# A change to a kernel

A Trainium2 kernel in raw Bass. Each change is traced through the code before it is run; then its result is given, and at the end why.

## The inputs

From the reference program:

~~~python
kernel_name = 'mk_gnn_resnorm_d1_gnn_r64_a62aba'
_drawn_inputs = setup_inputs
def setup_inputs(seed: int=0):
    np.random.seed(seed)
    _w = jnp.asarray
    def _rec_inputs():
        import jax
        import jax.numpy as jnp
        _gk = jax.random.key(seed)
        x = -0.0003713 + 1 * jax.random.normal(jax.random.fold_in(_gk, 1), (100000, 128), jnp.float32)
        src = jax.random.randint(jax.random.fold_in(_gk, 2), (50000,), 0, 100000, jnp.int32)
        dst = jnp.minimum((100000 * jax.random.uniform(jax.random.fold_in(_gk, 3), (50000,)) ** 2.0).astype(jnp.int32), 99999)
        _o = jnp.argsort(dst, stable=True)
        src = src[_o]
        dst = dst[_o]
        edge_attr_64 = 0.000155561 + 1.00019 * jax.random.normal(jax.random.fold_in(_gk, 11), (50000, 64), jnp.float32)
        return (x, src, dst, edge_attr_64)
    x, src, dst, edge_attr_64 = _rec_inputs()
    def _L0_gnn_setup():
        import jax, jax.numpy as jnp
        import numpy as np
        N, E, D, ED = (100000, 9375, 128, 64)
        RMS_EPS = 1.1920929e-07
        DEG_POWER = 0.5
        key = jax.random.key(seed)
        ks = jax.random.split(key, 12)
        s = 0.05
        return {'x': jax.random.normal(ks[0], (N, D), jnp.float32), 'edge_index': jax.random.randint(ks[1], (2, E), 0, N, jnp.int32), 'edge_attr': jax.random.normal(ks[2], (E, ED), jnp.float32), 'W1n': jax.random.normal(ks[3], (D, D), jnp.float32) * s, 'b1n': jnp.zeros((D,), jnp.float32), 'W2n': jax.random.normal(ks[4], (D, D), jnp.float32) * s, 'b2n': jnp.zeros((D,), jnp.float32), 'W1e': jax.random.normal(ks[5], (ED, D), jnp.float32) * s, 'b1e': jnp.zeros((D,), jnp.float32), 'W2e': jax.random.normal(ks[6], (D, D), jnp.float32) * s, 'b2e': jnp.zeros((D,), jnp.float32), 'gin_eps': jnp.float32(0.0), 'rms_w': jnp.ones((D,), jnp.float32)}
    _L0_gnn_all = _L0_gnn_setup()
    _L0_gnn_in = {k: v for k, v in _L0_gnn_all.items() if k in ('W1n', 'b1n', 'W2n', 'b2n', 'W1e', 'b1e', 'W2e', 'b2e', 'gin_eps', 'rms_w')}
    del _L0_gnn_all
    return {'x': x, 'src': src, 'dst': dst, 'edge_attr_64': edge_attr_64, 'L0_gnn_W1n': _L0_gnn_in['W1n'], 'L0_gnn_b1n': _L0_gnn_in['b1n'], 'L0_gnn_W2n': _L0_gnn_in['W2n'], 'L0_gnn_b2n': _L0_gnn_in['b2n'], 'L0_gnn_W1e': _L0_gnn_in['W1e'], 'L0_gnn_b1e': _L0_gnn_in['b1e'], 'L0_gnn_W2e': _L0_gnn_in['W2e'], 'L0_gnn_b2e': _L0_gnn_in['b2e'], 'L0_gnn_gin_eps': _L0_gnn_in['gin_eps'], 'L0_gnn_rms_w': _L0_gnn_in['rms_w']}
def setup_inputs(seed=0):
    import zlib
    import numpy as np
    out = dict(_drawn_inputs(seed))
    spreads = {'L0_gnn_b1n': (0.0, 0.413),
     'L0_gnn_b2n': (0.0, 0.1),
     'L0_gnn_b1e': (0.0, 2.0),
     'L0_gnn_b2e': (0.0, 2.0),
     'L0_gnn_rms_w': (1.0, 0.2)}
    factors = {'edge_attr_64': 6.833, 'L0_gnn_W1e': 6.826, 'L0_gnn_W2e': 5.415}
    for name, (base, spread) in spreads.items():
        noise = np.random.default_rng([zlib.crc32(name.encode()), seed]).standard_normal(out[name].shape)
        drawn = base * np.exp(spread * noise) if base else spread * noise
        out[name] = jnp.asarray(drawn.astype(out[name].dtype))
    for name, factor in factors.items():
        out[name] = (out[name] * factor).astype(out[name].dtype)
    return out
~~~

## The kernel

This version passes the check below. Parts that the changes do not touch are left out, as marked.

~~~python
import concourse.bass as bass
from concourse import mybir
from contextlib import ExitStack
class Count:
    def __init__(self, i, per, base, first=1, last=2):
        self.i, self.per, self.base, self.first, self.last = i, per, base, first, last
    def __add__(self, k):
        return Count(self.i, self.per, self.base + k, self.first, self.last)
    def __sub__(self, k):
        return Count(self.i, self.per, self.base - k, self.first, self.last)
    def __mul__(self, k):
        return Count(self.i, self.per * k, self.base * k, self.first, self.last)
# ... lines 13 to 15 left out
    def below(self, limit):
        lo, hi = self.per * self.first + self.base, self.per * (self.last - 1) + self.base
        assert hi < limit or lo >= limit
        return hi < limit
    def value(self):
        return self.i * self.per + self.base if self.base >= 0 else self.i * self.per - -self.base
def build(nc, x, src, dst, edge_attr, W1n, b1n, W2n, b2n, W1e, b1e, W2e, b2e, gin_eps, rms_w, out):
# ... lines 23 to 28 left out
    P = 128
    N, D = x.shape
    E, ED = edge_attr.shape
# ... lines 32 to 34 left out
    TB = 4
    W = TB * P
    G = 7
    T = -(-E // (P * G * 2 * TB)) * G * 2 * TB
    TG = T // G
    SEG = P * TG
    BATCHES = T // TB
    GB = TG // TB
# ... lines 43 to 47 left out
    XS = 34
# ... lines 49 to 51 left out
    CHUNK = 14
    STAGES = 3
    CHUNKS = T // CHUNK
# ... lines 55 to 61 stand in the diff
    LOW = 2 * P
# ... lines 63 to 69 stand in the diff
    HIGHS = -(-N // KEYS)
    DIGIT = 2048
    CANDS = -(-E // DIGIT)
    COLS = HIGHS + CANDS
    assert COLS <= W // 2 and 2 * HIGH <= HIGHS * KCH and HIGH <= W and DIGIT * CANDS < 65504
    assert E < 65504 and (N + P) * 2 < 2 ** 24
# ... lines 76 to 78 left out
    SPB = BN // TB
    BROWS = BN * P
    BLOCKS = -(-N // BROWS)
    LASTC = (N - (BLOCKS - 1) * BROWS) // P
    assert 0 < LASTC < BN and NREM
    STEPS = SPB * BLOCKS
    XR, AR = 4, 4
    RR, ZR = 4, 16
# ... lines 87 to 94 stand in the diff
    spill_d = nc.dram_tensor("sums_scratch", (P, T, D), f32)
    with ExitStack() as ctx:
        def sb(name, shape, dt=f32):
            return ctx.enter_context(nc.sbuf_tensor(name, shape, dt))
        def sem(name):
            return ctx.enter_context(nc.semaphore(name))
        def sems(name, n):
            return [sem(f"{name}{i}") for i in range(n)]
        ident = sb("ident", [P, P])
# ... lines 104 to 124 left out
        bias = sb("bias", [P, 2, TB, D], bf16)
# ... lines 126 to 131 left out
        def sb(name, shape, dt=f32):
            return counting.enter_context(nc.sbuf_tensor(name, shape, dt))
        hi_i = sb("hi_i", [P, T], i32)
        lo_i = sb("lo_i", [P, T], i32)
        src_key_i = sb("src_key_i", [P, T], i32)
        src_top_i = sb("src_top_i", [P, T], i32)
        counting.close()
        listing = ctx.enter_context(ExitStack())
        def sb(name, shape, dt=f32):
            return listing.enter_context(nc.sbuf_tensor(name, shape, dt))
# ... lines 142 to 144 left out
        def sb(name, shape, dt=f32):
            return ctx.enter_context(nc.sbuf_tensor(name, shape, dt))
        staged = sb("staged", [P, STAGES, CHUNK, D])
        persistent, early = ctx, ctx.enter_context(ExitStack())
        def sb(name, shape, dt=f32):
            return early.enter_context(nc.sbuf_tensor(name, shape, dt))
        xs = sb("xs", [P, XS, TB, D])
        zeros = sb("zeros", [P, BN, D])
        dst_x = sb("dst_x", [P, G, TG + 2], i32)
        dst_hi = sb("dst_hi", [P, T])
        dst_step = sb("dst_step", [P, T])
        dst_low = sb("dst_low", [P, BATCHES])
        src_key = sb("src_key", [P, T])
        gidx_i = sb("gidx_i", [P, G, TG], i32)
        dst_f = sb("dst_f", [P, G, TG + 2])
        high_b = sb("high_b", [BATCHES, W], f16)
# ... lines 161 to 172 left out
        src_x = sb("src_x", [P, T], i32)
        src_top = sb("src_top", [P, T])
        cont = sb("cont", [P, T])
        length = sb("length", [P, T])
        deg = sb("deg", [P, DR, TB])
        root = sb("root", [P, 2, TB])
        ds = sb("ds", [P, 2, TB])
        digits = sb("digits", [P, KCH, COLS], f16)
        ea = sb("ea", [P, ER, 2 * TB, ED])
        highq = sb("highq", [P, ER, 2 * W], f16)
        stepping = early.enter_context(ExitStack())
        def sb(name, shape, dt=f32):
            return stepping.enter_context(nc.sbuf_tensor(name, shape, dt))
        steps = sb("steps", [P, CS, TB, LOW], f16)
        stepping.close()
        def sb(name, shape, dt=f32):
            return early.enter_context(nc.sbuf_tensor(name, shape, dt))
        picks = sb("picks", [P, 2, KCH, W], f16)
        summing = early.enter_context(ExitStack())
        def sb(name, shape, dt=f32):
            return summing.enter_context(nc.sbuf_tensor(name, shape, dt))
        oh_hi = sb("oh_hi", [P, CS, TB, HIGH], f16)
        cnt = sb("cnt", [P, 2, HIGH])
        cnt_i = sb("cnt_i", [P, 2, HIGH], i32)
        digit_i = sb("digit_i", [P, 2, HIGH], i32)
        change = sb("change", [P, P])
        corner = sb("corner", [P, 2, P])
        ones_f = sb("ones_f", [P, P])
# ... lines 201 to 205 left out
        cand_new = sb("cand_new", [P, CANDS])
        cand_own = sb("cand_own", [P, CANDS])
        cand_len = sb("cand_len", [P, CANDS])
        cand_len_i = sb("cand_len_i", [P, CANDS], i32)
        cand_low_i = sb("cand_low_i", [P, CANDS], i32)
        summing.close()
        def sb(name, shape, dt=f32):
            return early.enter_context(nc.sbuf_tensor(name, shape, dt))
        sums = sb("sums", [P, SUMP, 2 * TB, D])
        picked = sb("picked", [P, TB, COLS], f16)
        weights = sb("weights", [P, 2, TB, D])
        eaT = sb("eaT", [ED, 2, W])
        he = sb("he", [P, 2, W])
        msg = sb("msg", [P, 2, TB, D])
        early.close()
        def sb(name, shape, dt=f32):
            return persistent.enter_context(nc.sbuf_tensor(name, shape, dt))
        xn = sb("xn", [P, XR, BN, D])
# ... lines 224 to 244 left out
        ps = [ctx.enter_context(nc.psum_tensor(f"bank{i}", [P, 512], f32)) for i in range(8)]
        src_padded = sem("src_padded")
        dst_padded = sem("dst_padded")
        src_first = sem("src_first")
        src_rest = sem("src_rest")
        dst_in = sem("dst_in")
# ... lines 251 to 253 left out
        wts_in = sem("wts_in")
        bias_in = sem("bias_in")
        consts = sem("consts")
        ident_s = sem("ident_s")
# ... lines 258 to 262 left out
        dst_set = sem("dst_set")
        dst_cols = sem("dst_cols")
        src_parts = sem("src_parts")
        src_cols = sem("src_cols")
        high_turned = sem("high_turned")
        high_ready = sem("high_ready")
        high_out = sem("high_out")
        high_hot = sem("high_hot")
        steps_ready = sem("steps_ready")
        counted = sem("counted")
        cnt_ready = sem("cnt_ready")
        cnt_turned = sem("cnt_turned")
        digits_ready = sem("digits_ready")
        cand_in = sem("cand_in")
        cand_found = sem("cand_found")
        cand_summed = sem("cand_summed")
# ... lines 279 to 283 left out
        xs_in = sems("xs_in", XS)
# ... lines 285 to 294 left out
        eaT_done = sem("eaT_done")
        eaT_ready = sem("eaT_ready")
# ... lines 297 to 308 left out
        xn_in = sems("xn_in", XR)
# ... lines 310 to 321 left out
        xsc_ready = sem("xsc_ready")
# ... lines 323 to 332 left out
        fin_ready = sem("fin_ready")
# ... lines 334 to 340 left out
        def at(n):
            return n.value() if isinstance(n, Count) else n
        def need(eng, s, value):
            if isinstance(value, Count):
                assert value.per * value.first + value.base > 0
            if not (isinstance(value, int) and value <= 0):
                eng.wait_ge(s, at(value))
        def apart(eng, passed):
            eng.sem_inc(passed, 1)
        def run(eng, total, unroll, step, tail=0, peel=0):
            rounds = total // unroll - peel
            for n in range(unroll):
                step(n, n % unroll)
            with eng.Fori(1, rounds) as i:
                for u in range(unroll):
# ... lines 356 to 364 stand in the diff
            def looped(lo, hi):
# ... lines 366 to 383 stand in the diff
            if not isinstance(n, int) or n < STEPS + 4:
                return [(n - lag, u - lag)] if live(n - lag, STEPS) else []
            def reached(i):
                return min(STEPS + 4 - lag + 2 * (i - STEPS - 4), i - near)
            return [(m, m) for m in range(reached(n), min(reached(n + 1), STEPS))]
# ... lines 389 to 398 left out
        WEIGHTS = 8
# ... lines 400 to 402 left out
        DST_DMAS = G + 2
# ... lines 404 to 415 left out
        def store_step(eng, B, o, k):
            c, w = k * TB, min(TB, LASTC - k * TB)
            eng.wait_ge(fin_dve, SPB + k + 1)
            eng.wait_ge(fin_last, B * SPB + min(k + 1, SPB - 1))
            eng.dma_start(block_rows(out, B)[:, c:c + w, :], on[:, o, c:c + w, :]).then_inc(out_sent[o], 16)
        @block.sync
        def _(sp):
            def src_rows(lo, hi, s, n, landed):
                sp.dma_start(src_x[lo:hi, s * TG:s * TG + n],
                             bass.AP(src.tensor, (G - 1 - s) * SEG + lo * TG, [[TG, hi - lo], [1, n]])).then_inc(landed, 16)
            src_rows(0, ROWS, 0, TG, src_first)
            sp.wait_ge(src_padded, 1)
            src_rows(ROWS, FULL_P, 0, TG, src_first)
            src_rows(FULL_P, FULL_P + 1, 0, LAST_T, src_first)
# ... lines 430 to 435 stand in the diff
                    need(sp, agg_zeroed[k % ZERO_AHEAD], 16 * (k // ZERO_AHEAD))
                    sp.dma_start(ag_zero[:, c:c + w, :], zeros[:, 0:w, :]).then_inc(agg_zeroed[k % ZERO_AHEAD], 16)
            zero(0, 2)
            for o, i in ((w1e[:, :], W1e), (w2e[:, :], W2e), (w1n[:, :], W1n), (w2n[:, :], W2n),
# ... lines 440 to 443 left out
                sp.dma_start(o, i).then_inc(wts_in, 16)
# ... lines 445 to 451 left out
            sp.wait_ge(high_ready, 1)
            sp.dma_start(key_d[:].rearrange("(b c) -> b c", c=W), high_b[:, :]).then_inc(high_out, 16)
# ... lines 454 to 459 left out
            def edge_loads(q):
                s, first, v = q * 2 // GB, q * 2 * TB % TG, pair_rows(q)
                def rows(lo, hi, n):
                    sp.dma_start(ea[lo:hi, q % ER, 0:n, :].rearrange("p t d -> p (t d)"),
                                 bass.AP(edge_attr.tensor, ((G - 1 - s) * SEG + lo * TG + first) * ED,
                                         [[TG * ED, hi - lo], [1, n * ED]])).then_inc(ea_in[q % ER], 16)
# ... lines 466 to 496 left out
            sp.wait_ge(msg_ready, 2 * XS + SPB * XR)
# ... lines 498 to 511 left out
            for B in range(BLOCKS + OUT_LAG):
# ... lines 513 to 516 left out
                if XR <= B < BLOCKS:
                    sp.wait_ge(z_ready, (B - XR + 1) * SPB)
# ... lines 519 to 525 left out
                elif C >= 0:
                    sp.wait_ge(fin_ready, (C + 1) * SPB)
# ... lines 528 to 531 left out
            for o in range(OR):
                blocks = len(range(o, BLOCKS, OR))
                sp.wait_ge(out_sent[o], 16 * (blocks + SPB * int((BLOCKS - 1) % OR == o)))
        @block.gpsimd
        def _(pool):
            pool.memset(src_x[ROWS:P, 0:TG], 0).then_inc(src_padded, 1)
            pool.wait_ge(src_padded, 1)
            pool.memset(ident[:, :], 0.0).then_inc(consts, 1)
            pool.memset(low_m[:, :], 1.0).then_inc(consts, 1)
            pool.memset(up_m[:, :], 1.0).then_inc(consts, 1)
            pool.iota(iota_i[:, :], pattern=[[1, HIGH]], base=0, channel_multiplier=0).then_inc(consts, 1)
            pool.wait_ge(consts, 3)
            pool.affine_select(out=ident[:, :], in_=ident[:, :], compare_op=ALU.not_equal, fill=1.0, base=0,
                               pattern=[[-1, P]], channel_multiplier=1).then_inc(ident_s, 1)
            pool.iota(key_i[:, :], pattern=[[P, KCH]], base=0, channel_multiplier=1).then_inc(consts, 1)
            pool.iota(gidx_i[:, :, :], pattern=[[-SEG, G], [1, TG]], base=(G - 1) * SEG + 1, channel_multiplier=TG
                      ).then_inc(consts, 1)
            pool.iota(block_i[:, :], pattern=[[-BROWS, BLOCKS]], base=N - BROWS, channel_multiplier=0).then_inc(consts, 1)
            pool.iota(fin_no_i[:, :], pattern=[[1, 1]], base=N, channel_multiplier=1).then_inc(consts, 1)
            pool.affine_select(out=low_m[:, :], in_=low_m[:, :], compare_op=ALU.is_gt, fill=0.0, base=0,
                               pattern=[[-1, P]], channel_multiplier=1).then_inc(consts, 1)
# ... lines 553 to 563 stand in the diff
                    pool.wait_ge(src_rest, 16 * (G - 1))
                pool.indirect_dma_start(out=xs[:, b % XS, j, :], out_offset=None, in_=x,
                                        in_offset=bass.IndirectOffsetOnAxis(ap=src_x[:, t:t + 1], axis=0)
                                        ).then_inc(xs_in[b % XS], 16)
# ... lines 568 to 590 left out
            def join(s):
# ... lines 592 to 598 left out
                pool.indirect_dma_start(out=agg_rows, out_offset=bass.IndirectOffsetOnAxis(ap=fin_i[:, s:s + 1], axis=0),
                                        in_=joined[:, s, :], in_offset=None, bounds_check=N + P - 1,
                                        oob_is_err=True, compute_op=ALU.add).then_inc(group_done, 16)
# ... lines 602 to 605 left out
            pool.wait_ge(src_first, 48)
# ... lines 607 to 614 left out
            for t in range(T):
                scatter_on(t)
            join(G - 1)
# ... lines 618 to 624 stand in the diff
                    apart(pool, pool_passed)
                    for j in range(TB):
                        last = pool.tensor_scalar(xsc[:, s % 2, j, :], xn[:, xsl, h + j, :], rms[:, s, j:j + 1], 1.0,
# ... lines 628 to 637 stand in the diff
                        tiles = ()
                    if h == 0:
                        pool.wait_ge(mean_ready, at(B + 1))
                        pool.wait_ge(rstd_ready, at(B + 1))
                        need(pool, out_sent[o], B // OR * 16)
                        apart(pool, pool_passed)
                    for j in tiles:
                        last = pool.tensor_scalar(on[:, o, h + j, :], z[:, v, j, :],
                                                  neg_mean[:, v // SPB, h + j:h + j + 1],
# ... lines 647 to 653 stand in the diff
                act.dma_start(dst_x[lo:hi, s, first:first + n],
                              bass.AP(dst.tensor, (G - 1 - s) * SEG + lo * TG + first - 1, [[TG, hi - lo], [1, n]])
                              ).then_inc(dst_in, 16)
# ... lines 657 to 659 left out
            for s in range(1, G - 1):
                dst_rows(0, P, s, 0, TG + 2)
            dst_rows(0, 1, G - 1, 1, TG + 1)
# ... lines 663 to 684 stand in the diff
                act.activation(eaT[:, u % 2, :], ps[2][0:ED, :], ACT.Copy).then_inc(eaT_ready, 1)
            def edge_step(b):
                m, r = b - 3, (b - 3) % 2
                if 0 <= m < BATCHES:
                    act.wait_ge(root_ready, m + 1)
                    need(act, weighed, m - 1)
                    act.activation(ds[:, r, :], root[:, r, :], ACT.Copy, scale=eps_inv[:, 0:1]).then_inc(ds_ready, 1)
                if b < BATCHES:
                    act.wait_ge(h_done, b + 1)
                    need(act, m_done, b - 1)
                    act.activation(he[:, b % 2, :], ps[3][:, :], ACT.Relu, bias=b1e_c[:, 0:1]).then_inc(h_ready, 1)
                if 0 <= m < BATCHES:
                    act.wait_ge(msg_ready, m + 1)
                    act.wait_ge(ds_ready, m + 1)
                    need(act, summed, (m - 1) * TB)
                    for j in range(TB):
                        last = act.activation(weights[:, r, j, :], msg[:, r, j, :], ACT.Copy,
                                              scale=ds[:, r, j:j + 1])
# ... lines 703 to 710 left out
                if b >= GB + JOIN_STEP and (b - JOIN_STEP) % GB == 0:
                    s = (b - JOIN_STEP) // GB - 1
                    act.wait_ge(tails_summed, s + 1)
                    act.activation(joined[:, s, :], ps[3][:, 0:D], ACT.Copy).then_inc(joined_ready, 1)
            act.wait_ge(eps_ready, 1)
            act.wait_ge(wts_in, 16 * WEIGHTS)
# ... lines 717 to 719 left out
            def root_variance(k, c):
                act.wait_ge(variance_ready, at(k + 1))
# ... lines 722 to 724 left out
            def node_step(n, u):
                m, v, s = n - 6, (u - 6) % ZR, (u - 6) % 4
                if live(m, STEPS):
                    act.wait_ge(ssq_ready, at(m + 1))
# ... lines 729 to 732 left out
                if live(m, STEPS):
                    act.wait_ge(cT_done, at(m + 1))
                    need(act, hn_done, m - 1)
                    act.activation(cT[:, s, :], ps[s][:, :], ACT.Copy).then_inc(cT_ready, 1)
                m, s = n - 3, (u - 3) % 2
                if live(m, STEPS):
                    act.wait_ge(hn_done, at(m + 1))
                    need(act, o_done, m - 1)
                    act.activation(hn[:, s, :], ps[2 + s][:, :], ACT.Relu, bias=b1n_c[:, 0:1]).then_inc(hn_ready, 1)
# ... lines 742 to 748 left out
                if live(m, STEPS):
                    act.wait_ge(res_ready, at(m + 1))
                    if s == 0:
                        need(act, variance_ready, m // SPB - 3)
                    for j in range(TB):
                        last = act.activation(squares[:, j, :], res[:, s, j, :], ACT.Square,
                                              accum_out=ssq[:, v // SPB, s * TB + j:s * TB + j + 1])
# ... lines 756 to 762 stand in the diff
                    for j in range(TB - share, TB):
                        last = act.activation(on[:, o, h + j, :], z[:, v, j, :], ACT.Identity,
                                              bias=offset[:, v // SPB, h + j:h + j + 1],
                                              scale=rstd[:, v // SPB, h + j:h + j + 1])
                    if share:
# ... lines 768 to 772 left out
        def _(dve):
            done = [0]
            def link(ins):
                done[0] += 1
                ins.then_inc(dchain, 1)
                dve.wait_ge(dchain, done[0])
            dve.memset(dst_x[:, :, :], NO_NODE).then_inc(dst_padded, 1)
# ... lines 780 to 782 left out
            link(dve.memset(ln_eps[:, :], LN_EPS * RMS_EPS))
            def by_group(tile):
                return tile[:, :].rearrange("p (g t) -> p g t", t=TG)
            dve.wait_ge(dst_in, DST_DMAS * 16)
            dve.tensor_scalar(by_group(hi_i), dst_x[:, :, 1:TG + 1], 8, None, ALU.arith_shift_right)
            link(dve.tensor_scalar(by_group(lo_i), dst_x[:, :, 1:TG + 1], LOW - 1, None, ALU.bitwise_and))
# ... lines 789 to 806 stand in the diff
                yield
                dve.tensor_tensor(new_g, here, before, ALU.not_equal)
                yield
# ... lines 810 to 849 left out
                dve.tensor_scalar(thr_i[:, :], thr_f[:, :], 16.0, None, ALU.mult).then_inc(thr_ready, 1)
                yield
                dve.wait_ge(consts, 11)
# ... lines 853 to 878 left out
            def make_joins():
                dve.wait_ge(ends_turned, 1)
                tail = dst_f[:, :, TG:TG + 1]
# ... lines 882 to 925 left out
                dve.memset(ones_f[:, :], 1.0).then_inc(cand_found, 1)
                yield
                tail = dst_f[:, :, TG]
# ... lines 929 to 957 left out
                dve.wait_ge(wts_in, 16 * WEIGHTS)
# ... lines 959 to 973 left out
            def count_step(b):
                s = b % CS
                need(dve, counted, b - CS + 1)
                for j in range(TB):
                    t = b * TB + j
                    if j < TB - 1:
                        dve.tensor_scalar(oh_hi[:, s, j, :], iota_h[:, :], dst_hi[:, t:t + 1], None,
                                          ALU.is_equal).then_inc(high_hot, 1)
                    else:
                        dve.tensor_scalar(steps[:, s, j, :], iota_h[:, 0:LOW], dst_low[:, b:b + 1], 0.5,
                                          ALU.is_ge, ALU.subtract)
                        dve.tensor_scalar(oh_hi[:, s, j, :], iota_h[:, :], dst_hi[:, t:t + 1], 2.0,
                                          ALU.is_equal, ALU.mult).then_inc(high_hot, 1)
                    if j % (TB // OPS) == 0 and LISTS_AT <= b:
                        next(lists if b < JOINS_AT else joins, None)
            for b in range(BATCHES):
# ... lines 990 to 995 stand in the diff
            dve.tensor_tensor(change[:, 1:P], ident[:, 1:P], ident[:, 0:P - 1], ALU.subtract)
            dve.tensor_copy(change[:, 0:1], ident[:, 0:1])
            link(dve.memset(corner[:, :, :], 0.0))
            dve.tensor_copy(corner[:, 0, 0:1], ident[:, P - 1:P])
            dve.tensor_scalar(corner[:, 1, 0:1], ident[:, P - 1:P], -1.0, None, ALU.mult)
            dve.wait_ge(counted, BATCHES)
            dve.tensor_copy(cnt[:, 0, :], ps[0][:, 0:HIGH])
            dve.tensor_copy(cnt[:, 1, :], ps[1][:, 0:HIGH]).then_inc(cnt_ready, 1)
            def pick_column(b, c):
                return dve.tensor_scalar(picks[:, b % 2, c, :], highq[:, b // 2 % ER, b % 2 * W:(b % 2 + 1) * W], key_no[:, c:c + 1], None, ALU.is_equal)
            def pick_columns(b):
                dve.wait_ge(highq_in[0], 16)
                for c in range(KCH):
                    last = pick_column(b, c)
# ... lines 1010 to 1017 stand in the diff
            dve.wait_ge(cnt_turned, 1)
            dve.tensor_scalar(cnt_i[:, 0, :], ps[4][:, 0:HIGH], 0.5, 0.25, ALU.mult, ALU.add)
            link(dve.tensor_scalar(cnt_i[:, 1, :], ps[5][:, 0:HIGH], 0.5, 0.25, ALU.mult, ALU.add))
            link(dve.tensor_scalar(digit_i[:, :, :], cnt_i[:, :, :], DIGIT - 1, None, ALU.bitwise_and))
# ... lines 1022 to 1027 left out
            last.then_inc(digits_ready, 1)
# ... lines 1029 to 1038 left out
            def floor_degrees(b):
                dve.wait_ge(deg_picked, b + 1)
                dve.scalar_tensor_tensor(deg[:, b % DR, :], deg[:, b % DR, :], 1.0, length[:, b * TB:(b + 1) * TB],
                                         ALU.max, ALU.mult).then_inc(deg_floored, 1)
# ... lines 1043 to 1045 left out
            def sum_tile(b, j):
# ... lines 1047 to 1054 left out
                dve.scalar_tensor_tensor(sums[:, q, k, :], sums[:, (q - (k == 0)) % SUMP, (k - 1) % (2 * TB), :],
                                         cont[:, t:t + 1], weights[:, b % 2, j, :],
                                         ALU.mult, ALU.add).then_inc(summed, 1)
            def messages(b):
                s = b % 2
                dve.wait_ge(xs_in[b % XS], (b // XS + 1) * 16 * TB)
                dve.wait_ge(m_done, b + 1)
                need(dve, weighed, b - 1)
                dve.tensor_tensor(msg[:, s, :, :].rearrange("p j d -> p (j d)"), ps[4 + s][:, :],
                                  xs[:, b % XS, :, :].rearrange("p j d -> p (j d)"), ALU.add).then_inc(msg_ready, 1)
# ... lines 1065 to 1095 left out
            def invert_spread(k, c):
                dve.wait_ge(spread_ready, at(k + 1))
                need(dve, fin_last, (k - 3) * SPB)
                dve.reciprocal(rstd[:, c, :], spread[:, c % 2, :]).then_inc(rstd_ready, 1)
            def set_offset(k, c):
                dve.wait_ge(rstd_ready, at(k + 1))
                dve.tensor_tensor(offset[:, c, :], neg_mean[:, c, :], rstd[:, c, :], ALU.mult
                                  ).then_inc(offset_ready, 1)
            def part_means(k, c):
                dve.wait_ge(parts_ready, at(k + 1))
                dve.scalar_tensor_tensor(between[:, c % 2, :], apart2[:, c % 2, :], 32.0, apart2[:, c % 2, :],
                                         ALU.mult, ALU.mult).then_inc(between_ready, 1)
# ... lines 1108 to 1110 left out
            def sum_parts(k, c):
                dve.wait_ge(between_ready, at(k + 1))
                dve.tensor_tensor(total[:, c % 2, :], between[:, c % 2, :], within[:, c % 2, :], ALU.add
                                  ).then_inc(total_ready, 1)
            def set_variance(k, c):
                dve.wait_ge(total_ready, at(k + 1))
                need(dve, spread_ready, k - 1)
                dve.scalar_tensor_tensor(variance[:, c % 2, :], ssq[:, c, :], LN_EPS, total[:, c % 2, :],
                                         ALU.mult, ALU.add).then_inc(variance_ready, 1)
# ... lines 1120 to 1123 left out
            def node_step(n, u):
                m, s = n - 4, (u - 4) % RR
                if live(m, STEPS):
                    _, xsl, _, h = place(m, u - 4)
                    dve.wait_ge(o_done, at(m + 1))
                    need(dve, ssq_ready, m - RR + 1)
                    need(dve, q_ready, m - RR + 1)
                    dve.tensor_tensor(res[:, s, :, :].rearrange("p j d -> p (j d)"), ps[4 + s % 2][:, :],
                                      xn[:, xsl, h:h + TB, :].rearrange("p j d -> p (j d)"),
                                      ALU.add).then_inc(res_ready, 1)
# ... lines 1134 to 1136 left out
                if u % SPB == 0 and live(k, BLOCKS):
                    dve.wait_ge(stats_ready, at((k + 1) * SPB))
# ... lines 1139 to 1143 left out
                if live(m, STEPS):
                    dve.wait_ge(res_ready, at(m + 1))
                    need(dve, z_ready, m)
                    dve.tensor_tensor(ps[7][:, :], res[:, s, :, :].rearrange("p j d -> p (j d)"), ps[6][:, :],
                                      ALU.mult).then_inc(q_ready, 1)
                m, v = n - 8, (u - 8) % ZR
                if live(m, STEPS):
                    dve.wait_ge(z_ready, at(m + 1))
# ... lines 1152 to 1159 left out
                if u % SPB == 1 and live(k, BLOCKS) and not late(k):
                    invert_spread(k, c)
                    if isinstance(k, int) and k == BLOCKS - 3:
                        set_offset(k, c)
                k, c = (n - 18) // SPB, ((u - 18) // SPB) % 4
                if u % SPB == 2 and live(k, BLOCKS) and not late(k) and not (isinstance(k, int) and k == BLOCKS - 3):
                    set_offset(k, c)
# ... lines 1167 to 1173 stand in the diff
                    need(dve, fin_ready, m - ZR + 1)
                    need(dve, fin_last, m - ZR + 1)
                    for j in range(TB):
# ... lines 1177 to 1184 stand in the diff
                    dve.tensor_tensor(z[:, v, :, :].rearrange("p j d -> p (j d)"), ps[7][:, :],
# ... lines 1186 to 1192 stand in the diff
                        need(dve, out_sent[o], B // OR * 16)
                    dve.tensor_scalar(on[:, o, h, :], z[:, v, 0, :], neg_mean[:, v // SPB, h:h + 1],
                                      rstd[:, v // SPB, h:h + 1], ALU.add, ALU.mult).then_inc(fin_ready, 1)
                m, v = n - 16, (u - 16) % ZR
                if late(m // SPB) and m < STEPS:
# ... lines 1198 to 1200 left out
                    for j in (0, 1) if B == BLOCKS - 1 else (2,):
                        last = dve.tensor_scalar(on[:, o, h + j, :], z[:, v, j, :],
                                                 neg_mean[:, v // SPB, h + j:h + j + 1],
                                                 rstd[:, v // SPB, h + j:h + j + 1], ALU.add, ALU.mult)
                    last.then_inc(fin_dve, 1)
            for q in range(2):
                dve.wait_ge(spilled[q], 16 * len(range(q, PAIRS, 2)))
# ... lines 1208 to 1219 stand in the diff
                    pe.wait_ge(high_hot, b * TB + j + 1)
                    pe.wait_ge(steps_ready, b * (TB - 1) + min(j + 1, TB - 1))
                    first, end = b == 0 and j == 0, b == BATCHES - 1 and j == TB - 1
                    for half in range(2):
                        last = pe.matmul(ps[half][:, 0:HIGH], steps[:, s, j, half * P:(half + 1) * P], oh_hi[:, s, j, :],
                                         start=first, stop=end)
                last.then_inc(counted, 1)
            def turn_rows():
                pe.wait_ge(high_ready, 1)
                pe.wait_ge(ends_ready, 1)
                for k in range(3):
                    for s in range(G):
# ... lines 1232 to 1251 stand in the diff
                        last = pe.matmul(count_bank(b, tile), picks[:, s, c, tile * P:(tile + 1) * P], digits[:, c, :],
                                         start=c == 0, stop=c == KCH - 1)
                last.then_inc(second_counted if half else first_counted, 1)
# ... lines 1255 to 1260 left out
            def edge_step(b, u):
                s, r = u % 2, (u - 1) % 2
                if live(b, BATCHES):
                    pe.wait_ge(eaT_ready, at(b + 1))
                    need(pe, h_ready, b)
                    need(pe, joined_ready, (b - 1 - JOIN_STEP) // GB)
                    pe.matmul(ps[3][:, :], w1e[:, :], eaT[:, s, :], start=True, stop=True).then_inc(h_done, 1)
# ... lines 1268 to 1271 left out
                if live(b - 1, BATCHES):
# ... lines 1273 to 1275 left out
                    pe.wait_ge(h_ready, at(b))
# ... lines 1277 to 1284 left out
            def join_tails(s, b):
                q, k = ((s + 1) * TG - 1) // (2 * TB) % SUMP, ((s + 1) * TG - 1) % (2 * TB)
                pe.wait_ge(summed, (s + 1) * TG)
                pe.wait_ge(h_ready, min(b + 1, BATCHES))
                pe.matmul(ps[3][:, 0:D], same[:, s, :], sums[:, q, k, :], start=True, stop=True
                          ).then_inc(tails_summed, 1)
# ... lines 1291 to 1298 stand in the diff
            pe.wait_ge(deg_picked, BATCHES)
            pe.wait_ge(joined_ready, G)
            def node_step(n, u):
                m, s = n - 4, (u - 4) % 2
                if live(m, STEPS):
# ... lines 1304 to 1306 left out
                    pe.wait_ge(hn_ready, at(m + 1))
# ... lines 1308 to 1312 left out
                if live(m, STEPS):
                    B, xsl, asl, h = place(m, u - 1)
                    pe.wait_ge(xn_in[xsl], at(block_loads(B, XR)))
# ... lines 1316 to 1321 left out
                    else:
                        pe.wait_ge(ag_in[asl], at(ag_landed(B, asl)))
# ... lines 1324 to 1328 left out
                if live(m, STEPS):
                    pe.wait_ge(cT_ready, at(m + 1))
                    need(pe, hn_ready, m - 1)
                    pe.matmul(ps[2 + s][:, :], w1n[:, :], cT[:, s, :], start=True, stop=True).then_inc(hn_done, 1)
# ... lines 1333 to 1351 left out
~~~

## The check

Each version is built for the chip and then run in the instruction-level simulator with its race detector on. The run must end, and the outputs must be finite and agree with the reference within bounds. A version can fail by a data race, a semaphore race, a deadlock, NaN or inf, wrong values, a read of memory that it has not written, or a refusal by the build. The simulator fills memory that was never written with NaN and refuses most reads of bytes that still belong to an earlier tile.

## Change 1, to the kernel above

~~~diff
--- before.py
+++ after.py
@@ -55,7 +55,7 @@
     assert TG % CHUNK == 0 and T % CHUNK == 0
     DR = 4
     JOIN_STEP = 5
-    JOIN_AT = 8
+    JOIN_AT = 2
     ROWS = FULL_P // 32 * 32
     SKIP = 1000000.0
     BIG = 65536.0
@@ -63,7 +63,7 @@
     HIGH = -(-N // LOW)
     HIGH += HIGH % 2
     CS = 4
-    LISTS_AT, TURN_AT, JOINS_AT, OPS = 3, 36, 42, 2
+    KEYS_AT, KEYS_TURN_AT, LISTS_AT, TURN_AT, JOINS_AT, OPS = 1, 3, 8, 40, 46, 2
     CHUNK_BITS = 2
     KCH = 1 << CHUNK_BITS
     KEYS = KCH * P
@@ -87,8 +87,8 @@
     OUT_LAG = 6
     OR = 4
     SPLIT = BLOCKS - 4
-    ALONE = 128
-    assert ALONE % (SPB * XR) == 0 and ALONE <= SPLIT * SPB
+    MIX_ALONE, END_ALONE = 120, 104
+    assert MIX_ALONE <= SPLIT * SPB and END_ALONE <= SPLIT * SPB
     agg_d = nc.dram_tensor("agg_scratch", (N + P, D), f32)
     agg_rows = agg_d[:, :]
     key_d = nc.dram_tensor("src_key_scratch", (T * P,), f16)
@@ -180,6 +180,7 @@
         digits = sb("digits", [P, KCH, COLS], f16)
         ea = sb("ea", [P, ER, 2 * TB, ED])
         highq = sb("highq", [P, ER, 2 * W], f16)
+        eaT = sb("eaT", [ED, 2, W])
         stepping = early.enter_context(ExitStack())
         def sb(name, shape, dt=f32):
             return stepping.enter_context(nc.sbuf_tensor(name, shape, dt))
@@ -214,7 +215,6 @@
         sums = sb("sums", [P, SUMP, 2 * TB, D])
         picked = sb("picked", [P, TB, COLS], f16)
         weights = sb("weights", [P, 2, TB, D])
-        eaT = sb("eaT", [ED, 2, W])
         he = sb("he", [P, 2, W])
         msg = sb("msg", [P, 2, TB, D])
         early.close()
@@ -356,9 +356,11 @@
                     step(Count(i, unroll, u, 1, rounds), u)
             for n in range(rounds * unroll, total + tail):
                 step(n, n % unroll)
-        def run_nodes(eng, step, tail, begin=0):
+        def run_nodes(eng, step, tail, alone_too=True):
             unroll = SPB * XR
-            rounds, alone = STEPS // unroll, ALONE // unroll
+            rounds = STEPS // unroll
+            first = min(MIX_ALONE + 6, END_ALONE + 16) // unroll
+            then = -(-max(MIX_ALONE + 7, END_ALONE + 20) // unroll)
             def written(lo, hi):
                 for n in range(lo, hi):
                     step(n, n % unroll)
@@ -366,18 +368,20 @@
                 with eng.Fori(lo, hi) as i:
                     for u in range(unroll):
                         step(Count(i, unroll, u, lo, hi), u)
-            if begin == 0 and alone > 3:
+            if alone_too:
                 written(0, 3 * unroll)
-                looped(3, alone)
-                written(ALONE, ALONE + 2 * unroll)
-            else:
-                written(begin, ALONE + 2 * unroll)
-            looped(alone + 2, rounds)
+                looped(3, first)
+            written(first * unroll, then * unroll)
+            looped(then, rounds)
             written(rounds * unroll, STEPS + tail)
-        def solo(m):
-            return m < ALONE if isinstance(m, int) else m.below(ALONE)
         def live(n, total):
             return not isinstance(n, int) or 0 <= n < total
+        def below(m, limit):
+            return m < limit if isinstance(m, int) else m.below(limit)
+        def mixed_alone(m):
+            return below(m, MIX_ALONE)
+        def ended_alone(m):
+            return below(m, END_ALONE)
         def late(B):
             return isinstance(B, int) and B >= BLOCKS - 2
         def scaled_steps(n, u, lag, near):
@@ -430,6 +434,7 @@
             for s in range(1, G):
                 src_rows(0, P, s, TG, src_rest)
             sp.wait_ge(zero_set, 1)
+            sp.wait_ge(dst_in, DST_DMAS * 16)
             def zero(first, last):
                 for k in range(first, min(last, ZERO_TILES)):
                     c, w = k * BN, min(BN, NPP - k * BN)
@@ -553,11 +558,8 @@
             pool.affine_select(out=up_m[:, :], in_=up_m[:, :], compare_op=ALU.is_gt, fill=0.0, base=0,
                                pattern=[[1, P]], channel_multiplier=-1).then_inc(consts, 1)
             pool.memset(ones_b[:, :], 1.0).then_inc(consts, 1)
-            COUNT_LEAD = 16
             def gather(t):
                 b, j = t // TB, t % TB
-                if j == 0 and b < XS:
-                    need(pool, counted, min(BATCHES, t - COUNT_LEAD))
                 if j == 0 and b >= XS:
                     pool.wait_ge(msg_ready, b - XS + 1)
                 if t == TG:
@@ -618,7 +620,7 @@
             pool.wait_ge(group_done, 16 * G)
             def node_step(n, u):
                 m, s = n - 6, (u - 6) % 4
-                if live(m, STEPS) and not solo(m):
+                if live(m, STEPS) and not mixed_alone(m):
                     _, xsl, _, h = place(m, u - 6)
                     pool.wait_ge(rms_ready, at(m + 1))
                     need(pool, z_ready, m - 1)
@@ -628,10 +630,10 @@
                                                   ALU.mult, ALU.mult)
                     last.then_inc(xsc_ready, 1)
                 for m, w in scaled_steps(n, u, 18, 15):
-                    if solo(m):
+                    if ended_alone(m):
                         continue
-                    if isinstance(m, int) and m == ALONE:
-                        pool.wait_ge(fin_ready, ALONE)
+                    if isinstance(m, int) and m == END_ALONE:
+                        pool.wait_ge(fin_ready, END_ALONE)
                     v, B, o, h = w % ZR, m // SPB, (w // SPB) % OR, (w % SPB) * TB
                     tiles = range(TB - 1 if not isinstance(B, int) or B < SPLIT else 2)
                     if isinstance(B, int) and B == BLOCKS - 1:
@@ -647,7 +649,7 @@
                                                   rstd[:, v // SPB, h + j:h + j + 1], ALU.add, ALU.mult)
                     if tiles:
                         last.then_inc(fin_ready, 1)
-            run_nodes(pool, node_step, 15, ALONE)
+            run_nodes(pool, node_step, 15, alone_too=False)
         @block.scalar
         def _(act):
             def dst_rows(lo, hi, s, first, n):
@@ -663,22 +665,25 @@
             dst_rows(1, P, G - 1, 0, TG + 2)
             act.wait_ge(consts, 4)
             act.activation(iota_h[:, :], iota_i[:, :], ACT.Copy).then_inc(iota_set, 1)
-            act.wait_ge(src_parts, 1)
-            act.activation(src_key[:, :], src_key_i[:, :], ACT.Copy).then_inc(src_cols, 1)
-            act.activation(src_top[:, :], src_top_i[:, :], ACT.Copy).then_inc(src_cols, 1)
-            act.wait_ge(high_turned, 1)
-            act.activation(high_b[:, :], ps[2][0:BATCHES, :], ACT.Copy).then_inc(high_ready, 1)
-            act.wait_ge(dst_in, DST_DMAS * 16)
-            act.activation(dst_f[:, :, :], dst_x[:, :, :], ACT.Copy).then_inc(dst_set, 1)
             act.wait_ge(dst_cols, 1)
             act.wait_ge(iota_set, 1)
-            def count_step(b, u):
-                s = u % CS
+            def count_step(b):
+                s = b % CS
                 need(act, counted, b - CS + 1)
                 for j in range(TB - 1):
                     act.activation(steps[:, s, j, :], iota_h[:, 0:LOW], ACT.Sign,
-                                   bias=dst_step[:, bass.ds(at(b * TB + j), 1)]).then_inc(steps_ready, 1)
-            run(act, BATCHES, CS, count_step)
+                                   bias=dst_step[:, b * TB + j:b * TB + j + 1]).then_inc(steps_ready, 1)
+            for b in range(BATCHES):
+                count_step(b)
+                if b == KEYS_AT:
+                    act.wait_ge(src_parts, 1)
+                    act.activation(src_key[:, :], src_key_i[:, :], ACT.Copy).then_inc(src_cols, 1)
+                    act.activation(src_top[:, :], src_top_i[:, :], ACT.Copy).then_inc(src_cols, 1)
+                if b == KEYS_AT + 2:
+                    act.activation(dst_f[:, :, :], dst_x[:, :, :], ACT.Copy).then_inc(dst_set, 1)
+                if b == KEYS_AT + 3:
+                    act.wait_ge(high_turned, 1)
+                    act.activation(high_b[:, :], ps[2][0:BATCHES, :], ACT.Copy).then_inc(high_ready, 1)
             def take_inputs(b, u):
                 act.wait_ge(eaT_done, at(b + 1))
                 need(act, h_done, b - 1)
@@ -692,6 +697,8 @@
                 if b < BATCHES:
                     act.wait_ge(h_done, b + 1)
                     need(act, m_done, b - 1)
+                    if b == 0:
+                        act.wait_ge(digits_ready, 1)
                     act.activation(he[:, b % 2, :], ps[3][:, :], ACT.Relu, bias=b1e_c[:, 0:1]).then_inc(h_ready, 1)
                 if 0 <= m < BATCHES:
                     act.wait_ge(msg_ready, m + 1)
@@ -756,7 +763,7 @@
                     last.then_inc(ssq_ready, 1)
                 for m, w in scaled_steps(n, u, 20, 16):
                     v, B, o, h = w % ZR, m // SPB, (w // SPB) % OR, (w % SPB) * TB
-                    share = 3 if solo(m) else 1 if not isinstance(B, int) or B < SPLIT else 2 if B < BLOCKS - 2 else 1 if B < BLOCKS - 1 else 2 if m < STEPS - 1 else 0
+                    share = 3 if ended_alone(m) else 1 if not isinstance(B, int) or B < SPLIT else 2 if B < BLOCKS - 2 else 1 if B < BLOCKS - 1 else 2 if m < STEPS - 1 else 0
                     act.wait_ge(offset_ready, at(B + 1))
                     if h == 0:
                         need(act, out_sent[o], B // OR * 16)
@@ -789,18 +796,14 @@
             dve.tensor_copy(dst_hi[:, :], hi_i[:, :])
             dve.tensor_copy(dst_low[:, :], lo_i[:, :].rearrange("p (b j) -> p b j", j=TB)[:, :, TB - 1])
             dve.tensor_scalar(dst_step[:, :], lo_i[:, :], -1.0, 0.5, ALU.mult, ALU.add).then_inc(dst_cols, 1)
-            dve.wait_ge(src_first, 48)
-            dve.wait_ge(src_rest, 16 * (G - 1))
-            dve.tensor_scalar(src_key_i[:, :], src_x[:, :], KEYS - 1, None, ALU.bitwise_and)
-            dve.tensor_scalar(src_top_i[:, :], src_x[:, :], 7 + CHUNK_BITS, None, ALU.arith_shift_right).then_inc(src_parts, 1)
             dve.wait_ge(iota_set, 1)
             dve.wait_ge(dst_cols, 1)
-            dve.wait_ge(src_cols, 2)
-            dve.wait_ge(consts, 11)
-            dve.wait_ge(dst_set, 1)
             here, before, after = dst_f[:, :, 1:TG + 1], dst_f[:, :, 0:TG], dst_f[:, :, 2:TG + 2]
             gidx_g, far_g, sca_g, eqn_g, new_g, fst_g, start_g, left_g, keep_g = [by_group(t) for t in temps]
             def make_lists():
+                dve.wait_ge(src_cols, 2)
+                dve.wait_ge(consts, 11)
+                dve.wait_ge(dst_set, 1)
                 dve.tensor_copy(gidx_g, gidx_i[:, :, :])
                 yield
                 dve.memset(keep[:, :], 1.0)
@@ -990,6 +993,12 @@
                 if b == TURN_AT:
                     for _ in lists:
                         pass
+                if b == KEYS_AT:
+                    dve.wait_ge(src_first, 48)
+                    dve.wait_ge(src_rest, 16 * (G - 1))
+                    dve.tensor_scalar(src_key_i[:, :], src_x[:, :], KEYS - 1, None, ALU.bitwise_and)
+                    dve.tensor_scalar(src_top_i[:, :], src_x[:, :], 7 + CHUNK_BITS, None, ALU.arith_shift_right
+                                      ).then_inc(src_parts, 1)
                 count_step(b)
             for _ in joins:
                 pass
@@ -1010,8 +1019,8 @@
                 last.then_inc(picks_ready, 1)
             pick_columns(0)
             dve.wait_ge(cand_summed, 1)
-            dve.tensor_scalar(cand_len_i[:, :], ps[2][:, 0:CANDS], 0.25, None, ALU.add)
-            link(dve.tensor_tensor(cand_new[:, :], cand_new[:, :], ps[2][:, 0:CANDS], ALU.mult))
+            dve.tensor_scalar(cand_len_i[:, :], ps[6][:, 0:CANDS], 0.25, None, ALU.add)
+            link(dve.tensor_tensor(cand_new[:, :], cand_new[:, :], ps[6][:, 0:CANDS], ALU.mult))
             link(dve.tensor_scalar(cand_low_i[:, :], cand_len_i[:, :], 65536 - DIGIT, None, ALU.bitwise_and))
             link(dve.tensor_copy(cand_len[:, :], cand_low_i[:, :]))
             link(dve.scalar_tensor_tensor(cand_len[:, :], cand_new[:, :], 0.0, cand_len[:, :], ALU.is_gt, ALU.mult))
@@ -1167,7 +1176,7 @@
                 chain(n, u, 12, 0, True, part_means)
                 chain(n, u, 14, 2, True, invert_spread)
                 m, v = n - 7, (u - 7) % ZR
-                if live(m, STEPS) and solo(m):
+                if live(m, STEPS) and mixed_alone(m):
                     _, xsl, _, h = place(m, u - 7)
                     dve.wait_ge(rms_ready, at(m + 1))
                     dve.wait_ge(q_ready, at(m + 1))
@@ -1177,8 +1186,8 @@
                         last = dve.scalar_tensor_tensor(z[:, v, j, :], xn[:, xsl, h + j, :], rms[:, v % 4, j:j + 1],
                                                         ps[7][:, j * D:(j + 1) * D], ALU.mult, ALU.add)
                     last.then_inc(z_ready, 1)
-                if live(m, STEPS) and not solo(m):
-                    dve.wait_ge(xsc_ready, at(m + 1 - ALONE))
+                if live(m, STEPS) and not mixed_alone(m):
+                    dve.wait_ge(xsc_ready, at(m + 1 - MIX_ALONE))
                     dve.wait_ge(q_ready, at(m + 1))
                     need(dve, fin_ready, m - ZR + 1)
                     need(dve, fin_last, m - ZR + 1)
@@ -1186,7 +1195,7 @@
                                       xsc[:, v % 2, :, :].rearrange("p j d -> p (j d)"), ALU.add).then_inc(z_ready, 1)
                 chain(n, u, 12, 0, True, sum_parts)
                 m, v = n - 18, (u - 18) % ZR
-                if live(m, STEPS) and solo(m):
+                if live(m, STEPS) and ended_alone(m):
                     B, o, h = m // SPB, (v // SPB) % OR, (v % SPB) * TB
                     if h == 0:
                         dve.wait_ge(rstd_ready, at(B + 1))
@@ -1208,12 +1217,6 @@
             run_nodes(dve, node_step, 16)
         @block.tensor
         def _(pe):
-            pe.wait_ge(ident_s, 1)
-            pe.wait_ge(src_cols, 1)
-            for j in range(TB):
-                last = pe.transpose(ps[2][0:BATCHES, j * P:(j + 1) * P],
-                                    src_key[:, :].rearrange("p (b j) -> p j b", j=TB)[:, j, :], ident[:, :])
-            last.then_inc(high_turned, 1)
             def count_step(b):
                 s = b % CS
                 for j in range(TB):
@@ -1232,20 +1235,24 @@
                         last = pe.transpose(ps[ROW_BANKS[k][s // TB]][:, s % TB * P:(s % TB + 1) * P], rows_b[:, k, s, :],
                                             ident[:, :])
                 last.then_inc(ends_turned, 1)
+            def turn_keys():
+                pe.wait_ge(ident_s, 1)
+                pe.wait_ge(src_cols, 1)
+                for j in range(TB):
+                    last = pe.transpose(ps[2][0:BATCHES, j * P:(j + 1) * P],
+                                        src_key[:, :].rearrange("p (b j) -> p j b", j=TB)[:, j, :], ident[:, :])
+                last.then_inc(high_turned, 1)
             for b in range(BATCHES):
+                if b == KEYS_TURN_AT:
+                    turn_keys()
                 if b == TURN_AT:
                     turn_rows()
                 count_step(b)
             pe.wait_ge(cand_found, 1)
-            pe.matmul(ps[2][:, 0:CANDS], ones_f[:, :], cand_own[:, :], start=True, stop=True).then_inc(cand_summed, 1)
-            pe.wait_ge(cnt_ready, 1)
-            pe.matmul(ps[4][:, 0:HIGH], change[:, :], cnt[:, 0, :], start=True, stop=False)
-            pe.matmul(ps[4][:, 0:HIGH], corner[:, 0, :], cnt[:, 1, :], start=False, stop=True)
-            pe.matmul(ps[5][:, 0:HIGH], change[:, :], cnt[:, 1, :], start=True, stop=False)
-            pe.matmul(ps[5][:, 0:HIGH], corner[:, 1, :], cnt[:, 0, :], start=False, stop=True).then_inc(cnt_turned, 1)
-            pe.wait_ge(wts_in, 16 * WEIGHTS)
+            pe.matmul(ps[6][:, 0:CANDS], ones_f[:, :], cand_own[:, :], start=True, stop=True).then_inc(cand_summed, 1)
             def pick_counts(b, s, half):
                 pe.wait_ge(picks_ready, b + 1)
+                pe.wait_ge(digits_ready, 1)
                 need(pe, deg_picked if half else first_picked, b - 1)
                 for tile in range(half * TB // 2, (half + 1) * TB // 2):
                     for c in range(KCH):
@@ -1291,8 +1298,13 @@
             pe.wait_ge(consts, 11)
             pe.wait_ge(bias_ready, 1)
             pe.wait_ge(lists_ready, 1)
-            pe.wait_ge(digits_ready, 1)
             turn_inputs(0, 0)
+            pe.wait_ge(cnt_ready, 1)
+            pe.matmul(ps[4][:, 0:HIGH], change[:, :], cnt[:, 0, :], start=True, stop=False)
+            pe.matmul(ps[4][:, 0:HIGH], corner[:, 0, :], cnt[:, 1, :], start=False, stop=True)
+            pe.matmul(ps[5][:, 0:HIGH], change[:, :], cnt[:, 1, :], start=True, stop=False)
+            pe.matmul(ps[5][:, 0:HIGH], corner[:, 1, :], cnt[:, 0, :], start=False, stop=True).then_inc(cnt_turned, 1)
+            pe.wait_ge(wts_in, 16 * WEIGHTS)
             for b in range(BATCHES + JOIN_STEP + 1):
                 edge_step(b, b)
             pe.wait_ge(msg_ready, BATCHES)
~~~

### Trace

1. The hunks in order.
- `JOIN_AT` 8→2.
- Batch constants: keys at 1 and 3, lists at 8, turn at 40, joins at 46.
- `ALONE` splits into `MIX_ALONE=120` and `END_ALONE=104`.
- `eaT` moves in front of `stepping`.
- `run_nodes` gets new loop bounds, and `solo` becomes two predicates.
- SP waits on `dst_in` before zeroing.
- Pool's `counted` wait in `gather` goes.
- Pool's node guards and entry change.
- ACT's count loop is unrolled with the key, `dst_f` and `high_b` copies inside it; `he` at b=0 waits on `digits_ready`; `share` uses the new predicate.
- DVE's key split moves to b=1, and three waits move into `make_lists`.
- The candidate sum moves from bank 2 to bank 6.
- DVE node guards change.
- PE's key transposes move to b=3, `turn_inputs(0,0)` precedes the count differencing (banks 4, 5), and `digits_ready` is awaited in `pick_counts`.

2. Shapes. T = ceil(50000/7168)·56 = 392, BATCHES = 98, TG = 56, GB = 14, HIGH = 392, COLS = 196+25 = 221. The printed relations (`ALONE` 128, blocks of BN·128 rows) fit SPB = 4, XR = 4 and unroll 16, giving BLOCKS = 49, STEPS = 196 and 12 rounds. BN itself is not printed.

3. Can the moved key work deadlock the count?
- DVE at b=1 waits `src_first` 48 and `src_rest` 96, both fed by SP DMAs issued ahead of SP's new wait. It then increments `src_parts`.
- ACT issues `count_step(0)` and `count_step(1)` (`counted` targets -3 and -2, so no wait), then waits `src_parts` and increments `src_cols` twice.
- PE does steps 0 to 2, then at b=3 waits `ident_s` and `src_cols` 1 and transposes into bank 2.
- ACT after b=3 copies `dst_f`. After b=4 (`counted` 1 needed) it waits `high_turned`, which PE gives before its own step 3.
- DVE at b=8 needs `counted` 5, then `dst_set`, which ACT gave after b=3.
- No cycle. The middle trip b=40: DVE drains `lists` before step 40, needing `counted` 37. PE waits `high_ready` (ACT b=4) and `ends_ready` before its step 40. The last trip, b=97, needs `counted` 94.

4. Are the dropped waits covered?
- ACT no longer waits `dst_in` before reading `dst_x`. It waits `dst_cols`, which DVE increments after `dve.wait_ge(dst_in, DST_DMAS * 16)`.
- `make_lists` writes temporaries that may share bytes with `src_key_i` and `src_top_i`, since `counting` was closed first. `dve.wait_ge(src_cols, 2)` heads the generator, so both ACT reads are over.
- DVE reads `ident` for `change` after the lists have waited `consts` 11, and after `counted`, which follows PE's `ident_s` wait.

5. SP's new `dst_in` wait sits before zeroing and the weights. Those DMAs come from the ACT queue and need `dst_padded`, DVE's first increment. Nothing there needs SP's later work.

6. Does removing the Pool throttle expose `xs`?
- Slot b formerly waited for `counted` min(98, 4b-16), so slots 0 to 4 never waited.
- `xs` lies past `staged` (3·14·128·4 = 21504 bytes), while `counting` takes 6272 and nine temporaries take 14112. The lines that allocate the listing tiles are left out.
- Reuse still waits `msg_ready, b - XS + 1`, and indices still wait `src_first` and `src_rest`. The throttle looks like pacing.

7. `JOIN_AT` is consumed in left-out lines. `joined_ready` s+1 comes from ACT at b = 14(s+1)+5. Whether Pool has issued enough gathers before waiting on it rests on unseen code. The 34 gather slots leave wide room, but this stays a residual risk.

8. What does the `eaT` move overlay?
- `eaT` takes 4096 bytes outside both overlays. `picks` still lies exactly on `steps` (8192 each), guarded by `dve.wait_ge(counted, BATCHES)`.
- Relative to the summing base, `sums`, `picked` and `weights` keep their place. `he` and `msg` come 4096 lower, so they may land on `digit_i`, `change`, `corner`, `ones_f` or the `cand_*` tiles.
- Could ACT write `he` while DVE or PE still reads those? The new `act.wait_ge(digits_ready, 1)` at b=0 orders it: DVE increments `digits_ready` after `cnt_turned` and `cand_summed`, hence after PE read `change`, `corner` and `ones_f`. `msg` is written by DVE later still, behind `m_done`.
- ACT's early `eaT` write touches none of them. The total space cannot be formed from the printed lines.

9. Banks.
- Bank 2: keys are read by ACT before `high_ready`, which `turn_rows` awaits. `turn_inputs(0,0)` then writes it after `lists_ready`. DVE no longer reads candidates there, so the earlier transpose cannot overwrite them.
- Bank 6: PE writes candidates after its last count step and `cand_found`. DVE reads `ps[6][:, 0:CANDS]` after `cand_summed`. If `count_bank` uses bank 6, `pick_counts` now waits `digits_ready`, after that read.
- `ROW_BANKS` is left out. PE reaches the candidate matmul only after DVE's step 97, when 104 calls of `next(joins)` have been made.

10. Can the earlier `turn_inputs` hang? It waits `consts`, `bias_ready` and `lists_ready` before `cnt_turned`. A hang would follow if DVE gave `bias_ready` or `lists_ready` after waiting `cnt_turned`. Bias preparation likely comes earlier; the increments are left out. ACT waits `h_done` 1, then `digits_ready`. DVE gets `cnt_turned` from PE before `edge_step(0)`, so that order is acyclic.

11. Node loops. first = min(126,120)//16 = 7 and then = ceil(127/16) = 8.
- Loop 3..7 covers n = 48..111: DVE mix m ≤ 104 < 120, DVE end m ≤ 93 < 104, ACT end m ≤ 91.
- Straight code covers 112..127, loop 8..12 covers 128..191, the rest is written out.
- In the second loop, mix m ≥ 121 and end m ≥ 108, so `below` never straddles. The assertion holds.

12. Handover.
- Pool starts at n=112, mixes first at n=126 (m=120) and ends first at n=122 (m=104), so no step is lost.
- DVE at n=127 waits `xsc_ready` 121-120 = 1; at n=128 it waits 2.
- DVE gives `fin_ready` 104 increments (last at n=121). Pool waits `fin_ready` 104 before its first, so increments from the two engines are ordered.
- 104 and 120 are multiples of 4, so Pool enters at h=0 and takes the `rstd_ready` and `out_sent` waits for block 26.
- In between, DVE mixes m=119 at n=126 with `fin_ready` 104, already met. At n=127 it needs 105, which Pool gives at n=122.

13. Tiles per step for m in 104..119: Pool writes tiles 0..2 and ACT `share` 1 writes tile 3. Below 104, DVE writes tile 0 and ACT writes 1..3. Every `on` tile is covered once. Pool's `xsc` operands are SBUF.

14. Weighing. No printed line yields a fault. The riskiest new access is ACT's write of the lowered `he` over the summing tiles, closed by `act.wait_ge(digits_ready, 1)`. What remains is the unseen use of `JOIN_AT` and the unseen places of `bias_ready` and `lists_ready`, where a hang would be the failure. The forecast is a pass.

Verdict before the run: it passes the check (chance of passing: 82 in 100).

### Result

The version passed the check. It also gave the right result on a Trainium2 chip.

## Why change 1 passed

A near version failed with a data race:

~~~text
RaceCondition: Single-core race (core 0)
WRITE(eaT) without proper synchronization with prior op WRITE(change) which is DVE instruction #624, but this WRITE is only synchronized with DVE instructions through #623.
Prior Instruction I-9413 : DVE TensorTensor out=[dt.float32@change_set+1:[[128, 128], [1, 127]]] in=[dt.float32@ident_set+1:[[128, 128], [1, 127]], dt.float32@ident_set:[[128, 128], [1, 127]]] op=AluOpType.subtract 
Current Instruction I-4788 : ACT Activation wait:S[eaT_done]>=1 out=[dt.float32@eaT_set:[[1024, 64], [1, 512]]] in=[dt.float32@bank2_set:[[512, 64], [1, 512]], 0, 1, 0] func=ActivationFunctionType.Copy  update:S[eaT_ready]++1
~~~

From that version to this one:

~~~diff
--- before.py
+++ after.py
@@ -181,4 +181,5 @@
         ea = sb("ea", [P, ER, 2 * TB, ED])
         highq = sb("highq", [P, ER, 2 * W], f16)
+        eaT = sb("eaT", [ED, 2, W])
         stepping = early.enter_context(ExitStack())
         def sb(name, shape, dt=f32):
@@ -215,5 +216,4 @@
         picked = sb("picked", [P, TB, COLS], f16)
         weights = sb("weights", [P, 2, TB, D])
-        eaT = sb("eaT", [ED, 2, W])
         he = sb("he", [P, 2, W])
         msg = sb("msg", [P, 2, TB, D])
@@ -698,4 +698,6 @@
                     act.wait_ge(h_done, b + 1)
                     need(act, m_done, b - 1)
+                    if b == 0:
+                        act.wait_ge(digits_ready, 1)
                     act.activation(he[:, b % 2, :], ps[3][:, :], ACT.Relu, bias=b1e_c[:, 0:1]).then_inc(h_ready, 1)
                 if 0 <= m < BATCHES:
~~~

The easiest place to break is the scratch that `summing` and the edge tiles share. PE now runs `turn_inputs(0, 0)` before `pe.wait_ge(cnt_ready, 1)`, so ACT can copy bank 2 into `eaT` while DVE is still preparing the counts.

In the near version `eaT` was allocated after `summing.close()`, behind `weights`. Its message names the pair: ACT's write of `eaT`, waiting only on `eaT_done`, against the DVE subtract that writes `change`. ACT was ordered through DVE instruction 623, and that write is 624.

Here `eaT = sb("eaT", [ED, 2, W])` stands before `stepping` is entered, so it shares bytes with neither `steps` nor the `summing` tiles.

Without `eaT` behind `weights`, `he` and `msg` start 4096 bytes lower against those tiles. The added `act.wait_ge(digits_ready, 1)` at b = 0 keeps the first `he` write back. DVE gives `digits_ready` after its waits on `cand_summed` and `cnt_turned`, so PE's reads of `ones_f`, `change` and `corner` are over. A version with the new `eaT` place but without that wait was not run.

The rule comes from the message and the code: where another engine writes a tile that reuses bytes, it needs a semaphore path from the old tile's last access to the new write. The chip result is a separate run and also came out right.

The trace in hindsight. The forecast was right. Step 8 decided it: it placed `eaT` outside both overlays, found `he` and `msg` 4096 bytes lower, and closed `he` with the `digits_ready` wait. The near version's message confirms byte sharing with the `summing` tiles as a live hazard for `eaT` in its old place; no run shown reports it for `he` or `msg`. Step 7 (`JOIN_AT`), step 10 (where `bias_ready` and `lists_ready` are given), the `ROW_BANKS` and `count_bank` remarks in step 9, and the layout remark in step 6 rested on left-out lines. The pass settles, for this check, the doubts about a hang, a bank conflict, space and the removed Pool throttle.

To carry over. When a producer is moved ahead of a wait, check each tile that its consumers write against the scopes whose bytes it reuses. When a tile leaves such a region, check the tiles behind it too, since they may shift onto other old tiles.
